# A change to a kernel

A Trainium2 kernel in raw Bass. Each change is traced through the code before it is run; then its result is given, and at the end why.

## The inputs

From the reference program:

~~~python
kernel_name = 'mk_gnn_resnorm_d4_gnn_r32_1eed57'
~~~

The reference program's inputs, by name, type and shape:

~~~text
x: float32 [50000, 128]
src: int32 [100000]
dst: int32 [100000]
L0_gnn_W1: float32 [128, 256]
L0_gnn_b1: float32 [256]
L0_gnn_W2: float32 [256, 128]
L0_gnn_b2: float32 [128]
L1_gnn_ws0: float32 [128, 256]
L1_gnn_wn0: float32 [128, 256]
L1_gnn_b0: float32 [256]
L1_gnn_ws1: float32 [256, 256]
L1_gnn_wn1: float32 [256, 256]
L1_gnn_b1: float32 [256]
L1_gnn_ws2: float32 [256, 128]
L1_gnn_wn2: float32 [256, 128]
L1_gnn_b2: float32 [128]
L2_gnn_W_msg: float32 [128, 128]
L2_gnn_b_msg: float32 [128]
L2_gnn_W_att: float32 [256, 1]
L2_gnn_b_att: float32 [1]
L2_gnn_W_ih: float32 [384, 128]
L2_gnn_b_ih: float32 [384]
L2_gnn_W_hh: float32 [384, 128]
L2_gnn_b_hh: float32 [384]
L2_gnn_gamma: float32 [128]
L2_gnn_beta: float32 [128]
L3_gnn_W_neigh: float32 [128, 128]
L3_gnn_b_neigh: float32 [128]
L3_gnn_W_self: float32 [128, 128]
L3_gnn_b_self: float32 [128]
~~~

## The kernel

This version passes the check below. Parts that the changes do not touch are left out, as marked.

~~~python
import math
from contextlib import ExitStack
import concourse.bass as bass
from concourse import mybir
F32 = mybir.dt.float32
F32R = mybir.dt.float32r
BF16 = mybir.dt.bfloat16
I32 = mybir.dt.int32
U32 = mybir.dt.uint32
ALU = mybir.AluOpType
ACT = mybir.ActivationFunctionType
AX_X = mybir.AxisListType.X
P = 128
# ... lines 14 to 17 left out
BLK = 4
GRP = BLK * P
T = -(-NODES // GRP)
NPAD = T * GRP
LAST = NODES - (T - 1) * GRP
LASTP = LAST // BLK
SG = 4
SGN = SG * GRP
NSG = -(-T // SG)
KL = 5
K = 1 + SG * (KL - 1)
SLOTS = NSG * K
CELLS_ALL = NSG * SG * KL
# ... lines 31 to 33 left out
EC = -(-EDGES // P)
TAIL = EDGES - (P - 1) * EC
FULL = EDGES // (P * P)
LEFT = EDGES - FULL * P * P
LEAD = 4
CW = 800
PER = GRP // P * 2
COLS = CW // PER
OFFS = 6
# ... lines 43 to 50 stand in the diff
PADV = 2000000
MW = D + 4
KEEP = 4
# ... lines 54 to 83 left out
PIECES = ((0, 6), (6, 14), (14, 24), (24, 36), (36, 50), (50, 64), (64, 82), (82, T))
# ... lines 85 to 119 left out
def group_of(table, t, b=BLK):
    v = table.rearrange("(t p b) f -> t p (b f)", p=P, b=b)
    return v[bass.ds(t, 1)].rearrange("o p f -> (o p) f")
def slab_of(table, t):
    return table[bass.ds(t, 1)].rearrange("o p f -> (o p) f")
def build_program(nc, x, src, dst, w1, b1, w2, b2, ws0, wn0, sb0, ws1, wn1, sb1, ws2, wn2, sb2,
# ... lines 126 to 133 left out
    t_x0 = dram("t_x0", (2 * NPAD, D))
# ... lines 135 to 157 left out
    inv_n = sb("inv_n", [P, T * BLK])
    selfinv_n = sb("selfinv_n", [P, T * BLK])
    iota = sb("iota", [P, GRP])
    ident = sb("ident", [P, P])
# ... lines 162 to 196 left out
    bank = [top.enter_context(nc.psum_tensor(f"bank{i}", [P, 512], F32)) for i in range(8)]
# ... lines 198 to 208 left out
        def sem(self, name):
            self.own_sems.append(nc.alloc_semaphore(f"{self.name}_{name}"))
            return self.own_sems[-1]
# ... lines 212 to 238 left out
    def sort_and_scale():
        with ExitStack() as ctx:
            ph = Phase(ctx, "so")
            tmp, sem = ph.tile, ph.sem
            BL = FULL + 1
# ... lines 244 to 280 stand in the diff
            parted, started, ready = sem("parted"), sem("started"), sem("ready")
            picked, moved, judged, judgement = sem("picked"), sem("moved"), sem("judged"), sem("judgement")
            cummed, shifted, counted, rooted, inverted = (sem("cummed"), sem("shifted"), sem("counted"),
                                                          sem("rooted"), sem("inverted"))
            flipped, copied, kept_d = sem("flipped"), sem("copied"), sem("kept_d")
            loaded, scaled, stored = ph.sems("loaded", AHEAD), sem("scaled"), ph.sems("stored", AHEAD)
# ... lines 287 to 290 left out
            def by_block(tile):
                return tile[:, :].rearrange("p (j i) -> p j i", i=PER)
            def spread(small):
                return small[:, 0:COLS].rearrange("p (j o) -> p j o", o=1).broadcast_to([P, COLS, PER])
            def by_group(tile):
                return tile[:, :].rearrange("p (t b) -> p t b", b=BLK)
            @block.gpsimd
            def _(pool):
                pool.iota(idxi[:, :], pattern=[[1, GRP]], base=0, channel_multiplier=0).then_inc(made, 1)
                pool.iota(e_i[:, :], pattern=[[P, CW]], base=-LEAD * P, channel_multiplier=1).then_inc(made, 1)
                pool.iota(bound_i[:, :].rearrange("p (j i) -> p j i", i=PER), pattern=[[GRP, COLS], [0, PER]],
# ... lines 302 to 308 stand in the diff
                pool.memset(corner[:, :], 0.0).then_inc(made, 1)
                for k in range(KL):
                    pool.memset(low[:, k:k + 1], float(LOW[k])).then_inc(made, 1)
# ... lines 312 to 331 stand in the diff
                rest = LEFT // P
                for tile, e, off in ((si, src, 0), (di, dst, 0), (ni, dst, 1)):
                    sp.dma_start(tile[:, 0:FULL, :], e[off:off + many].rearrange("(b q p) -> q b p", q=P, p=P))\
                      .then_inc(got, 16)
                    sp.dma_start(tile[0:rest, FULL, :],
                                 e[off + many:off + many + rest * P].rearrange("(q p) -> q p", p=P))\
# ... lines 338 to 351 stand in the diff
                        load_rows(t - 2 + AHEAD)
                sp.wait_ge(copied, 2)
                sp.dma_start(dinv_d, rows[0]).then_inc(kept_d, 16)
# ... lines 355 to 358 left out
            @block.tensor
            def _(pe):
                pe.wait_ge(made, MADE)
# ... lines 362 to 374 stand in the diff
                    pe.matmul(bank[2 + n][:, :], zeros[:, 0:P], zeros[:, :], start=True, stop=False,
                              skip_group_check=True)
                pe.wait_ge(parted, 1)
                pe.matmul(bank[0][:, 0:COLS], ones[:, :], part[:, :], start=True, stop=True).then_inc(started, 1)
# ... lines 379 to 414 left out
                pe.matmul(bank[0][:, 0:5], ones[:, :], seen[:, :], start=True, stop=True).then_inc(judgement, 1)
                pe.wait_ge(inverted, len(PIECES))
                for i, tile in enumerate((dinv_n, inv_n)):
                    for k in range(BLK):
                        last = pe.transpose(bank[2 + i][0:T, k * P:(k + 1) * P], by_group(tile)[:, :, k], ident[:, :])
# ... lines 420 to 426 stand in the diff
                    act.wait_ge(counted, i + 1)
                    a, b = PIECES[i]
                    act.activation(root[:, a:b, :], root[:, a:b, :], ACT.Sqrt).then_inc(rooted, 1)
                take_root(0)
                for t in range(T):
# ... lines 432 to 434 left out
                    act.wait_ge(loaded[t % AHEAD], t // AHEAD * 16 + 16)
# ... lines 436 to 444 left out
            def _(dve):
                steps = [0]
                def then(ins):
                    steps[0] += 1
                    ins.then_inc(chain, 1)
                    dve.wait_ge(chain, steps[0])
                flat = [t[:, :, :].rearrange("p b i -> p (b i)") for t in (si, di, ni, sf, df, nf, ends)]
                si_, di_, ni_, sf_, df_, nf_, ends_ = flat
                coded_, scrap_ = (t.rearrange("p b i -> p (b i)") for t in (coded, scrap))
# ... lines 454 to 457 left out
                dve.memset(bm_r[:, :, :], 0.0).then_inc(padded, 1)
                dve.memset(d_t[:, 0:LEAD], float(PADV))
# ... lines 460 to 526 stand in the diff
                then(dve.tensor_tensor(more[:, :], start[:, 2:COLS + 2], start[:, 1:COLS + 1], ALU.subtract))
                dve.tensor_tensor(by_block(a), by_block(above), spread(here), ALU.mult)
                then(dve.tensor_scalar(more[:, :], more[:, :], -float(GRP), 0.0, ALU.add, ALU.max))
                v = base[:, 1:COLS + 1].rearrange("p (g r) -> p g r", r=SG)
                w = more[:, :].rearrange("p (g r) -> p g r", r=SG)
                dve.tensor_tensor(by_block(c), by_block(rank), spread(start), ALU.subtract)
                then(dve.tensor_copy(v[:, :, 1], w[:, :, 0]))
                dve.tensor_tensor(c[:, :], c[:, :], a[:, :], ALU.subtract)
                then(dve.tensor_tensor(v[:, :, 2], v[:, :, 1], w[:, :, 1], ALU.add))
                then(dve.tensor_tensor(v[:, :, 3], v[:, :, 2], w[:, :, 2], ALU.add))
                dve.tensor_scalar(over[:, :], c[:, :], float(GRP), None, ALU.is_ge)
# ... lines 538 to 569 stand in the diff
                def upward(n, m):
                    return iota[:, 0:m].rearrange("p (o i) -> p o i", o=1).broadcast_to([P, n, m])
                def lay_values(j):
                    if j >= 2:
# ... lines 574 to 584 stand in the diff
                    dve.wait_ge(moved, LAST_ROUND[i] + 1)
                    t0, t1 = PIECES[i]
                    at = t0 * BLK % 256 * 2
# ... lines 588 to 593 stand in the diff
                def count_nodes(i):
                    dve.wait_ge(shifted, i + 1)
                    t0, t1 = PIECES[i]
                    dve.tensor_tensor(deg[:, t0:t1, 1:BLK], cum[:, t0 + 1:t1 + 1, 1:BLK],
# ... lines 598 to 612 stand in the diff
                    dve.tensor_tensor(parts[n % PARTS][:, :, 0:m],
                                      spot[:, LEAD + n * PACK:LEAD + n * PACK + m].rearrange("p (o c) -> p o c", o=1)
                                      .broadcast_to([P, P, m]), ramp[:, :, 0:m], ALU.is_equal).then_inc(picked, 1)
                    for i in range(len(PIECES) - 1):
# ... lines 617 to 619 left out
                            count_nodes(i)
                        if n == LAST_ROUND[i] + (3 if i < 3 else 4):
# ... lines 622 to 633 stand in the diff
                then(last)
                for what, lo, hi in ((sums[0], 0, 3 * P), (sums[1], 3 * P, CELLS_ALL)):
                    v = what[:, 0:(hi - lo) * 4].rearrange("p (s f) -> p s f", f=4)
                    dve.scalar_tensor_tensor(out=near[:, lo:hi], in0=v[:, :, 3], scalar=256.0,
                                             in1=v[:, :, 2], op0=ALU.mult, op1=ALU.add)
# ... lines 639 to 656 stand in the diff
                    a1 = 1 + r * (KL - 1)
                    dve.tensor_copy(placed(idx)[:, :, a1:a1 + KL - 1], by_four(node)[:, :, r, 0:KL - 1])
                    last = dve.tensor_copy(placed(dcol)[:, :, a1:a1 + KL - 1], by_four(near)[:, :, r, 0:KL - 1])
                then(last)
                then(dve.scalar_tensor_tensor(out=filled[:, :], in0=near[:, :], scalar=0.0, in1=filled[:, :],
                                              op0=ALU.is_ge, op1=ALU.mult))
                dve.tensor_reduce(seen[:, 3:4], filled[:, :], AX_X, ALU.add)
                then(dve.tensor_tensor(by_four(near)[:, :, :, KL - 1], by_four(near)[:, :, :, KL - 1],
                                       apart[:, :].rearrange("p (o r) -> p o r", o=1).broadcast_to([P, NSG, SG]),
                                       ALU.add))
                then(dve.tensor_tensor(by_four(near)[:, :, :, KL - 1], by_four(near)[:, :, :, KL - 1],
# ... lines 668 to 674 stand in the diff
                then(dve.tensor_copy(total[:, :], bank[0][:, 0:5]))
                dve.tensor_tensor(total[:, 0:1], total[:, 0:1], total[:, 1:2], ALU.add)
                dve.tensor_scalar(total[:, 4:5], total[:, 4:5], float(NODES), None, ALU.not_equal)
                dve.tensor_scalar(total[:, 3:4], total[:, 3:4], float(EDGES - NODES), None, ALU.not_equal)
# ... lines 679 to 702 left out
    class EdgeRows:
        def __init__(self, ph, table, width, split=False):
# ... lines 705 to 713 left out
            self.gathered = ph.sems("rows_gathered", 2 * SG)
# ... lines 715 to 892 left out
    def load(sp, q, to, what, loaded, free=None, slots=2):
        if free is not None and not (isinstance(q.t, int) and q.t < slots):
            wait_for(sp, free, q.t - (slots - 1))
        sp.dma_start(to, what).then_inc(loaded, 16)
    def store(sp, q, to, what, made, stored):
        wait_for(sp, made, q.t + 1)
        sp.dma_start(to, what).then_inc(stored[q.d % len(stored)], 16)
    def all_stored(sp, *stored):
        for sems in stored:
            for u, sem in enumerate(sems):
# ... lines 903 to 913 left out
    def general_slots():
        with ExitStack() as ctx:
            ph = Phase(ctx, "gs")
            row, spot = ph.tile("row", [P, SLOTS], I32), ph.tile("spot", [P, 1], I32)
            spot_f = ph.tile("spot_f", [P, 1])
            made, link = ph.sem("made"), ph.sem("link")
            block = ctx.enter_context(nc.Block())
            def by_slot(tile):
                return tile[:, :].rearrange("p (g k) -> p g k", k=K)
            @block.gpsimd
            def _(pool):
                pool.iota(by_slot(row)[:, :, 0:1], pattern=[[0, NSG], [0, 1]], base=0, channel_multiplier=1)\
                    .then_inc(made, 1)
                pool.iota(by_slot(row)[:, :, 1:K], pattern=[[SGN, NSG], [P, K - 1]], base=0,
                          channel_multiplier=1).then_inc(made, 1)
                pool.iota(spot[:, :], pattern=[[0, 1]], base=0, channel_multiplier=1).then_inc(made, 1)
            @block.vector
            def _(dve):
                dve.wait_ge(made, 3)
# ... lines 933 to 941 left out
                dve.memset(spot[:, :], 0).then_inc(link, 1)
                dve.wait_ge(link, 2)
    summed_for = []
    def general_sums(table, width, kind="rows"):
        JUNK = NPAD + P
        sums = sums_by_width[width]
        with ExitStack() as ctx:
            ph = Phase(ctx, f"sums{len(summed_for)}")
            summed_for.append(table)
            si, di = ph.tile("src", [P, EC], I32), ph.tile("dst", [P, EC], I32)
# ... lines 952 to 957 left out
            same, scrap = ph.tile("same", [P, P]), ph.tile("scrap", [P, P])
# ... lines 959 to 961 left out
            part = ph.tile("part", [P, width])
            degs = ph.tile("degs", [P, T, BLK])
            made, filled, got, link = ph.sem("made"), ph.sem("filled"), ph.sem("got"), ph.sem("link")
            spread, matched, gathered = ph.sem("spread"), ph.sem("matched"), ph.sem("gathered")
            aimed, weighed, summed = ph.sem("aimed"), ph.sem("weighed"), ph.sem("summed")
            parted, added, copied = ph.sem("parted"), ph.sem("added"), ph.sem("copied")
# ... lines 968 to 971 left out
            def _(sp):
                sp.wait_ge(filled, 1)
# ... lines 974 to 982 left out
                sp.dma_start(sums[NPAD:NPAD + P, 0:width], zero[:, 0:width]).then_inc(copied, 16)
                sp.dma_start(sums[JUNK:JUNK + P, 0:width], zero[:, 0:width]).then_inc(copied, 16)
                moves = T + 2
                if kind != "ones":
                    sp.dma_start(table[NPAD:2 * NPAD, :], table[0:NPAD, :]).then_inc(copied, 16)
# ... lines 988 to 998 left out
                else:
                    sp.wait_ge(copied, 16 * moves)
                    sp.dma_start(table[0:NPAD, :], sums[0:NPAD, 0:width]).then_inc(copied, 16)
                    sp.wait_ge(copied, 16 * (moves + 1))
            @block.gpsimd
            def _(pool):
                pool.iota(jrow[:, :], pattern=[[0, 1]], base=JUNK, channel_multiplier=1).then_inc(made, 1)
                pool.iota(nowhere[:, :], pattern=[[0, EC]], base=NPAD, channel_multiplier=1).then_inc(made, 1)
                pool.memset(before[:, :], 0.0).then_inc(made, 1)
                pool.memset(ones[:, :], 1.0).then_inc(made, 1)
                pool.memset(rows[:, :], 1.0 if kind == "ones" else 0.0).then_inc(made, 1)
                pool.memset(theirs[:, :], 0.0).then_inc(made, 1)
                pool.wait_ge(made, 6)
                pool.affine_select(out=before[:, :], in_=before[:, :], compare_op=ALU.is_ge, fill=1.0,
                                   base=0, pattern=[[1, P]], channel_multiplier=-1).then_inc(made, 1)
                pool.wait_ge(copied, 16 * (T + (3 if kind != "ones" else 2)))
                with pool.Fori(0, EC) as c:
                    wait_for(pool, aimed, c + 1)
                    if gathers:
                        pool.indirect_dma_start(
                            out=rows[:, :], out_offset=None, in_=table[0:NPAD, :],
                            in_offset=bass.IndirectOffsetOnAxis(ap=s_now[:, :], axis=0),
                            bounds_check=NPAD - 1, oob_is_err=False).then_inc(gathered, 16)
                    if gathers == 2:
                        pool.indirect_dma_start(
                            out=theirs[:, :], out_offset=None, in_=table[0:NPAD, :],
                            in_offset=bass.IndirectOffsetOnAxis(ap=d_now[:, :], axis=0),
                            bounds_check=NPAD - 1, oob_is_err=False).then_inc(gathered, 16)
                    wait_for(pool, parted, c + 1)
                    pool.indirect_dma_start(
                        out=sums, out_offset=bass.IndirectOffsetOnAxis(ap=to_now[:, :], axis=0),
                        in_=part[:, :], in_offset=None, compute_op=ALU.add).then_inc(added, 16)
            @block.tensor
            def _(pe):
                pe.wait_ge(made, 7)
# ... lines 1034 to 1047 left out
            def _(dve):
                dve.memset(zero[:, :], 0.0).then_inc(link, 1)
                dve.memset(si[:, :], NOWHERE)
                dve.wait_ge(made, 7)
                dve.tensor_copy(di[:, :], nowhere[:, :]).then_inc(link, 1)
                dve.tensor_copy(junk[:, :], jrow[:, :]).then_inc(link, 1)
                dve.wait_ge(link, 3)
                dve.memset(ahead[:, :], 0.0).then_inc(filled, 1)
                dve.wait_ge(got, 64)
                links = 7 + (3 if gathers == 2 else 0)
                with dve.Fori(0, EC) as c:
                    at = [0]
                    def then(ins):
                        at[0] += 1
                        ins.then_inc(link, 1)
                        dve.wait_ge(link, c * links + (3 + at[0]))
# ... lines 1064 to 1086 left out
                    dve.memset(scrap[:, 0:1], 0.0).then_inc(weighed, 1)
                    dve.wait_ge(summed, c + 1)
                    dve.tensor_copy(part[:, :], bank[1][:, 0:width]).then_inc(parted, 1)
    def scale_degrees():
        with ExitStack() as ctx:
            ph = Phase(ctx, "scl")
            deg = ph.tile("deg", [T, GRP])
# ... lines 1094 to 1096 left out
            got, rooted, made = ph.sem("got"), ph.sem("rooted"), ph.sem("made")
            turned, kept, link = ph.sem("turned"), ph.sem("kept"), ph.sem("link")
            block = ctx.enter_context(nc.Block())
            @block.sync
            def _(sp):
                sp.dma_start(deg[:, :], deg_d).then_inc(got, 16)
                sp.wait_ge(made, 2)
                sp.dma_start(dinv_d, root[:, :]).then_inc(kept, 16)
                sp.dma_start(inv_d, b[:, :]).then_inc(kept, 16)
                sp.wait_ge(kept, 32)
# ... lines 1107 to 1111 left out
            def _(pe):
                pe.wait_ge(made, 2)
# ... lines 1114 to 1117 left out
                last.then_inc(turned, 1)
            @block.vector
            def _(dve):
                steps = [0]
                def then(ins):
                    steps[0] += 1
                    ins.then_inc(link, 1)
                    dve.wait_ge(link, steps[0])
                dve.wait_ge(got, 16)
                dve.tensor_scalar(a[:, :], deg[:, :], 1.0, None, ALU.add).then_inc(rooted, 1)
# ... lines 1128 to 1133 left out
                dve.memset(bn_mv[:, :], 0.0).then_inc(made, 2)
                dve.wait_ge(turned, 1)
# ... lines 1136 to 1142 left out
    def scale_x():
        with ExitStack() as ctx:
            ph = Phase(ctx, "sx")
            xin, xout = ph.pair("in", [P, GRP], n=4), ph.pair("out", [P, GRP], n=4)
# ... lines 1147 to 1173 left out
    def gcn_first():
        with ExitStack() as ctx:
            ph = Phase(ctx, "g1")
            e = EdgeRows(ph, t_x0, D, split=True)
            own_rows, xin = ph.pair("own", [P, GRP]), ph.pair("x", [P, GRP])
# ... lines 1179 to 1277 left out
    def gcn_second():
        with ExitStack() as ctx:
# ... lines 1280 to 1284 left out
            held, turned = ph.sem("held"), ph.sem("turned")
# ... lines 1286 to 1301 left out
            def _(pe):
# ... lines 1303 to 1307 left out
                def turn(q):
# ... lines 1309 to 1314 left out
                    last.then_inc(turned, 1)
# ... lines 1316 to 1325 left out
            def _(act):
                def hold(q):
                    act.wait_ge(e.summed, q.t + 1)
                    if not is_first(q.t):
                        act.wait_ge(turned, q.t - 1)
# ... lines 1331 to 1450 left out
    def sage_second():
        with ExitStack() as ctx:
# ... lines 1453 to 1455 left out
            xin = ph.pair("x", [P, GRP])
# ... lines 1457 to 1462 left out
            kept, added, rested = ph.sem("kept"), ph.sem("added"), ph.sem("rested")
# ... lines 1464 to 1575 left out
    def sage_third():
        with ExitStack() as ctx:
# ... lines 1578 to 1582 left out
            loaded, added, turned = ph.sems("loaded"), ph.sem("added"), ph.sem("turned")
# ... lines 1584 to 1698 left out
    def attend(kept):
        XS = 8
# ... lines 1701 to 1875 left out
    def batch_normed(kept):
        XS = 8
        with ExitStack() as ctx:
            ph = Phase(ctx, "bn")
            ln = PairedLayerNorm(ph)
            hin, xin = ph.pair("h", [P, GRP], n=XS), ph.pair("x", [P, GRP], n=XS)
            y, xout = ph.pair("y", [P, GRP], n=4), ph.pair("xout", [P, GRP], n=4)
            loaded_h, loaded_x = ph.sems("loaded_h", XS), ph.sems("loaded_x", XS)
            scaled, turned, stored = ph.sem("scaled"), ph.sem("turned"), ph.sems("stored", 4)
# ... lines 1885 to 2033 left out
    with top:
# ... lines 2035 to 2049 left out
        with nc.sbuf_tensor("kept", [P, -(-T // KEEP) * GRP], F32) as kept:
# ... lines 2051 to 2077 left out
~~~

## The check

Each version is built for the chip and then run in the instruction-level simulator with its race detector on. The run must end, and the outputs must be finite and agree with the reference within bounds. A version can fail by a data race, a semaphore race, a deadlock, NaN or inf, wrong values, a read of memory that it has not written, or a refusal by the build. The simulator fills memory that was never written with NaN and refuses most reads of bytes that still belong to an earlier tile. The race detector takes semaphore waits and drains, with what follows from them, as order. Queue order serves between TensorE's matmuls and transposes, except in the row-tile case below; on another engine it does not order a compute instruction's write after an earlier compute instruction's read, whatever the distance. It also counts as data races, when nothing orders them, two engines on one PSUM bank and 32-partition quadrant, reads included; two matmuls from different row tiles of one tiling mode into one bank and quadrant; and two Pool instructions in which different Q7 cores both read or both write the same 16 partitions, the cores being counted from each operand's start partition. A wait on an engine's compute instruction covers its earlier compute instructions. Most reads of SBUF or PSUM bytes last written under another tensor's name are refused, padding included.

## Change 1, to the kernel above

~~~diff
--- before.py
+++ after.py
@@ -43,8 +43,13 @@
 CELLS = 2 * BLK
 PACK = 16
 PIECE = 8 * PACK
-AHEAD = 11
+AHEAD = 29
+FRESH = 10
+SPENT = 12
 FAR = 1e6
+MID = 195
+JUDGE_ROUND = 2
+JUDGED_AT = 3
 PARTS = 3
 SELF = 1 << 22
 NOWHERE = 1 << 20
@@ -244,37 +249,47 @@
             si, di, ni = (tmp(n, [P, BL, P], I32) for n in ("src_i", "dst_i", "next_i"))
             sf, df, nf = (tmp(n, [P, BL, P]) for n in ("src_f", "dst_f", "next_f"))
             ends = tmp("ends", [P, BL, P])
-            coded, scrap = (t[:, :, :].bitcast(F32) for t in (si, di))
+            coded, scrap = (t[:, :, :].bitcast(F32) for t in (ni, di))
             seen, total = tmp("seen", [P, 5]), tmp("total", [P, 5])
             ones, zeros = tmp("ones", [P, P]), tmp("zeros", [P, 512], BF16)
             below, corner = tmp("below", [P, P]), tmp("corner", [P, P])
             idxi = tmp("iota_i", [P, GRP], I32)
             shift_i = tmp("shift_i", [P, PER], I32)
             e_f, bound, shift = tmp("edge_f", [P, CW]), tmp("bound", [P, CW]), tmp("shift", [P, PER])
+            since = tmp("since", [P, CW])
+            far_iota = tmp("far_iota", [P, CELLS])
             low, width, apart = tmp("low", [P, KL]), tmp("width", [P, KL]), tmp("apart", [P, SG])
             s_t, d_t = tmp("src_t", [P, CW]), tmp("dst_t", [P, CW])
             loop, d, rank = tmp("loop", [P, CW]), tmp("d", [P, CW]), tmp("rank", [P, CW])
             i1, i2, i3 = (tmp(f"int{i}", [P, CW], I32) for i in range(3))
-            e_i, bound_i, cell_i = i1, i2, i3
+            e_i, bound_i, since_i = i1, i2, i3
             a, b, c = (tmp(f"a{i}", [P, CW]) for i in range(3))
+            high_i, rest_i = c[:, :].bitcast(I32), tmp("rest_i", [P, CW], I32)
             above, over = tmp("above", [P, CW]), tmp("over", [P, CW])
             part, start = tmp("part", [P, COLS]), tmp("start", [P, COLS + 2])
             here, more, step = (tmp(n, [P, COLS]) for n in ("here", "more", "step"))
             base = tmp("base", [P, COLS + 1])
-            quad, cell = tmp("quad", [P, CW]), tmp("cell", [P, CW])
+            cell = tmp("cell", [P, CW])
             slot = e_f
             spot, ramp = tmp("spot", [P, CW], BF16), tmp("ramp", [P, P, PACK], BF16)
-            pack = [s_t, tmp("pack", [P, CW])]
+            pack, pack_e = [s_t, tmp("pack", [P, CW])], rest_i[:, :].bitcast(F32)
             hot, lit = tmp("hot", [P, PIECE, OFFS]), tmp("lit", [P, PIECE, CELLS])
             value = [tmp(f"value{u}", [P, PIECE, OFFS, 2]) for u in range(2)]
             count = [tmp(f"count{u}", [P, PIECE, CELLS]) for u in range(2)]
             parts = [tmp(f"parts{u}", [P, P, PACK], BF16) for u in range(PARTS)]
             filled, node, near = (tmp(n, [P, CELLS_ALL]) for n in ("filled", "node", "near"))
             spare = tmp("spare", [P, NSG])
+            lows_i = node[:, :].bitcast(I32)
             cum = tmp("cum", [P, T + 1, BLK])
             deg, root = tmp("deg", [P, T, BLK]), tmp("root", [P, T, BLK])
             rows = [t[:, :, :, :].rearrange("p c o f -> p (c o f)")[0:T, 0:GRP] for t in value]
-            xin = [tmp(f"x{u}", [P, GRP]) for u in range(AHEAD)]
+            spent = [t[:, 0:GRP] for t in (d, rank, a, b, c, above, over, loop, bound, since)] +\
+                    [t[:, 0:GRP].bitcast(F32) for t in (i1, i2)]
+            told = [t[:, :, :].rearrange("p b i -> p (b i)")[:, 0:GRP] for t in (sf, df, nf, ends)] +\
+                   [t[:, :, :].rearrange("p b i -> p (b i)")[:, 0:GRP].bitcast(F32) for t in (si, di, ni)]
+            xin = [tmp(f"x{u}", [P, GRP])[:, :] for u in range(FRESH)] + spent + told
+            assert len(spent) == SPENT and len(xin) == AHEAD
+            freed = sem("freed")
             made, padded, got, weighted = sem("made"), sem("padded"), sem("got"), sem("weights")
             chain, cast, marked = sem("chain"), sem("cast"), sem("marked")
             turned, kept, zeroed = sem("turned"), sem("kept"), sem("zeroed")
@@ -302,7 +317,14 @@
                           base=0, channel_multiplier=0).then_inc(made, 1)
                 pool.iota(shift_i[:, :], pattern=[[KL, PER]], base=24 - KL * LEAD, channel_multiplier=0)\
                     .then_inc(made, 1)
-                pool.iota(cell_i[:, :], pattern=[[1, CW]], base=20 - LEAD, channel_multiplier=0).then_inc(made, 1)
+                pool.iota(since_i[:, :].rearrange("p (j i) -> p j i", i=PER), pattern=[[GRP, COLS], [P, PER]],
+                          base=1 - GRP, channel_multiplier=1).then_inc(made, 1)
+                pool.iota(high_i.rearrange("p (k i) -> p k i", i=4), pattern=[[2, CW // 4], [0, 4]],
+                          base=-2 - MID, channel_multiplier=0).then_inc(made, 1)
+                pool.iota(rest_i[:, :].rearrange("p (k i) -> p k i", i=4), pattern=[[0, CW // 4], [P, 4]],
+                          base=-256, channel_multiplier=1).then_inc(made, 1)
+                pool.iota(lows_i.rearrange("p (g k) -> p g k", k=KL), pattern=[[GRP, CELLS_ALL // KL], [0, KL]],
+                          base=256, channel_multiplier=0).then_inc(made, 1)
                 pool.memset(zeros[:, :], 0.0).then_inc(made, 1)
                 pool.memset(ident[:, :], 0.0).then_inc(made, 1)
                 pool.memset(below[:, :], 0.0).then_inc(made, 1)
@@ -312,20 +334,20 @@
                     pool.memset(width[:, k:k + 1], float(WIDE[k])).then_inc(made, 1)
                 for r in range(SG):
                     pool.memset(apart[:, r:r + 1], float(SPARE * r + 1)).then_inc(made, 1)
-                pool.wait_ge(made, 9 + 2 * KL + SG)
+                pool.wait_ge(made, 12 + 2 * KL + SG)
                 for tile, base in ((ident, 0), (below, 1), (corner, 1 - P)):
                     pool.affine_select(out=tile[:, :], in_=tile[:, :], compare_op=ALU.not_equal, fill=1.0,
                                        base=base, pattern=[[-1, P]], channel_multiplier=1).then_inc(made, 1)
-            MADE = 12 + 2 * KL + SG
+            MADE = 15 + 2 * KL + SG
             @block.sync
             def _(sp):
                 def load_rows(t):
                     if t == T - 1:
-                        sp.dma_start(xin[t % AHEAD][0:LASTP, :],
+                        sp.dma_start(xin[t % AHEAD][0:LASTP],
                                      x[(T - 1) * GRP:NODES, :].rearrange("(p b) f -> p (b f)", b=BLK))\
                           .then_inc(loaded[t % AHEAD], 16)
                     else:
-                        sp.dma_start(xin[t % AHEAD][:, :], group_of(x[0:(T - 1) * GRP, :], t))\
+                        sp.dma_start(xin[t % AHEAD], group_of(x[0:(T - 1) * GRP, :], t))\
                           .then_inc(loaded[t % AHEAD], 16)
                 sp.wait_ge(padded, 2)
                 many = FULL * P * P
@@ -338,14 +360,21 @@
                       .then_inc(got, 16)
                     sp.dma_start(tile[rest:rest + 1, FULL, 0:LEFT - rest * P - off],
                                  e[off + many + rest * P:EDGES].rearrange("(o p) -> o p", o=1)).then_inc(got, 16)
-                for t in range(AHEAD):
+                for t in range(FRESH):
                     load_rows(t)
                 sp.wait_ge(padded, 4)
                 for to, what in loads:
                     sp.dma_start(to, what, allow_slow_non_contiguous=True).then_inc(weighted, 16)
+                sp.wait_ge(freed, 1)
+                for t in range(FRESH, FRESH + SPENT):
+                    load_rows(t)
                 for t in range(T):
+                    if t == JUDGED_AT:
+                        sp.wait_ge(freed, 2)
+                        for n in range(FRESH + SPENT, AHEAD):
+                            load_rows(n)
                     sp.wait_ge(scaled, t + 1)
-                    sp.dma_start(group_of(t_x0[0:NPAD, :], t), xin[t % AHEAD][:, :])\
+                    sp.dma_start(group_of(t_x0[0:NPAD, :], t), xin[t % AHEAD])\
                       .then_inc(stored[t % AHEAD], 16)
                     if 0 <= t - 2 < T - AHEAD:
                         sp.wait_ge(stored[(t - 2) % AHEAD], (t - 2) // AHEAD * 16 + 16)
@@ -362,13 +391,13 @@
                 for n in range(4):
                     pe.matmul(bank[4 + n][:, :], zeros[:, 0:P], zeros[:, :], start=True, stop=False,
                               skip_group_check=True)
+                pe.wait_ge(marked, 1)
+                for n in range(BL):
+                    last = pe.transpose(bank[2 + n // 4][:, n % 4 * P:(n % 4 + 1) * P], coded[:, n, :], ident[:, :])
+                last.then_inc(turned, 1)
                 pe.wait_ge(cast, 1)
                 for n in range(BL):
                     last = pe.transpose(bank[n // 4][:, n % 4 * P:(n % 4 + 1) * P], sf[:, n, :], ident[:, :])
-                last.then_inc(turned, 1)
-                pe.wait_ge(marked, 1)
-                for n in range(BL):
-                    last = pe.transpose(bank[2 + n // 4][:, n % 4 * P:(n % 4 + 1) * P], coded[:, n, :], ident[:, :])
                 last.then_inc(turned, 1)
                 pe.wait_ge(kept, 4)
                 for n in range(2):
@@ -420,7 +449,7 @@
                 last.then_inc(flipped, 1)
             @block.scalar
             def _(act):
-                act.wait_ge(turned, 1)
+                act.wait_ge(turned, 2)
                 act.activation(s_t[:, LEAD:LEAD + 512], bank[0][:, :], ACT.Copy).then_inc(kept, 1)
                 act.activation(s_t[:, LEAD + 512:CW], bank[1][:, 0:CW - LEAD - 512], ACT.Copy).then_inc(kept, 1)
                 def take_root(i):
@@ -460,67 +489,44 @@
                 dve.memset(s_t[:, 0:LEAD], 0.0)
                 dve.memset(start[:, :], 0.0)
                 dve.memset(base[:, :], 0.0)
-                dve.memset(cum[:, 0:1, :], 256.0)
+                dve.memset(cum[:, 0:1, :], -257.0 - 256.0 * MID)
                 dve.memset(ln_eps[:, :], LN_EPS)
                 then(dve.memset(ones[:, :], 1.0))
                 dve.wait_ge(made, MADE)
                 dve.tensor_copy(iota[:, :], idxi[:, :])
                 dve.tensor_copy(e_f[:, :], e_i[:, :])
                 dve.tensor_copy(bound[:, :], bound_i[:, :])
-                dve.tensor_scalar(cell_i[:, :], cell_i[:, :], 3, 2, ALU.logical_shift_right, ALU.logical_shift_left)
                 then(dve.tensor_scalar(shift_i[:, :], shift_i[:, :], 3, None, ALU.logical_shift_right))
-                dve.tensor_copy(cell[:, :], cell_i[:, :])
+                dve.tensor_copy(since[:, :], since_i[:, :])
                 then(dve.tensor_copy(shift[:, :], shift_i[:, :]))
-                dve.tensor_scalar(cell[:, :], cell[:, :], -1.0, 12.0 - FAR, ALU.mult, ALU.add)
+                dve.tensor_scalar(far_iota[:, :], iota[:, 0:CELLS], FAR, None, ALU.add)
                 then(dve.tensor_scalar(shift[:, :], shift[:, :], -1.0, 1.0, ALU.mult, ALU.add))
                 dve.tensor_copy(ramp[:, :, :], iota[:, 0:P].rearrange("p (i o) -> p i o", o=1)
                                 .broadcast_to([P, P, PACK]))
                 dve.wait_ge(got, 16 * 9)
                 dve.tensor_copy(df_, di_)
                 then(dve.tensor_copy(nf_, ni_))
+                then(dve.tensor_tensor(ends_, df_, nf_, ALU.not_equal))
+                dve.scalar_tensor_tensor(out=coded_, in0=ends_, scalar=float(SELF), in1=df_,
+                                         op0=ALU.mult, op1=ALU.add).then_inc(marked, 1)
                 dve.tensor_copy(sf_, si_).then_inc(cast, 1)
-                then(dve.tensor_tensor(ends_, df_, nf_, ALU.not_equal))
-                dve.scalar_tensor_tensor(out=coded_, in0=ends_, scalar=-float(SELF), in1=df_,
-                                         op0=ALU.mult, op1=ALU.add).then_inc(marked, 1)
-                dve.wait_ge(turned, 2)
+                dve.tensor_copy(a[:, :], high_i)
+                then(dve.tensor_copy(b[:, :], rest_i[:, :]))
+                then(dve.tensor_scalar(i2[:, :], b[:, :].bitcast(I32), 16, None, ALU.logical_shift_right))
+                then(dve.tensor_tensor(rest_i[:, :], i2[:, :], a[:, :].bitcast(I32), ALU.bitwise_or))
+                dve.wait_ge(turned, 1)
                 dve.tensor_copy(d_t[:, LEAD:LEAD + 512], bank[2][:, :]).then_inc(kept, 1)
                 then(dve.tensor_copy(d_t[:, LEAD + 512:CW], bank[3][:, 0:CW - LEAD - 512]))
-                then(dve.tensor_scalar(loop[:, :], d_t[:, :], 0.0, None, ALU.is_lt))
-                then(dve.scalar_tensor_tensor(out=d[:, :], in0=loop[:, :], scalar=float(SELF), in1=d_t[:, :],
+                dve.tensor_scalar(loop[:, :], d_t[:, :], float(SELF), None, ALU.is_ge).then_inc(kept, 1)
+                then(dve.scalar_tensor_tensor(out=a[:, :], in0=d_t[:, :], scalar=float(1 - SELF), in1=bound[:, :],
+                                              op0=ALU.add, op1=ALU.is_equal))
+                then(dve.tensor_tensor(a[:, :], a[:, :], since[:, :], ALU.mult))
+                dve.tensor_reduce(part[:, :], by_block(a), AX_X, ALU.add).then_inc(parted, 1)
+                dve.tensor_tensor(rank[:, :], e_f[:, :], d_t[:, :], ALU.subtract)
+                then(dve.scalar_tensor_tensor(out=d[:, :], in0=loop[:, :], scalar=-float(SELF), in1=d_t[:, :],
                                               op0=ALU.mult, op1=ALU.add))
-                dve.tensor_tensor(rank[:, :], e_f[:, :], d[:, :], ALU.subtract)
-                then(dve.tensor_copy(i1[:, :], d[:, :]))
-                dve.tensor_scalar(i2[:, :], i1[:, :], 2, None, ALU.logical_shift_right)
-                dve.tensor_scalar(i3[:, :], i1[:, :], BLK - 1, None, ALU.bitwise_and)
-                then(dve.tensor_scalar(i1[:, :], i1[:, :], GRP - 1, None, ALU.bitwise_and))
-                dve.tensor_copy(quad[:, :], i2[:, :])
-                dve.tensor_copy(b[:, :], i3[:, :])
-                then(dve.tensor_copy(a[:, :], i1[:, :]))
-                dve.tensor_tensor(cell[:, :], cell[:, :], b[:, :], ALU.add)
-                then(dve.scalar_tensor_tensor(out=a[:, :], in0=a[:, :], scalar=float(GRP - 1), in1=loop[:, :],
-                                              op0=ALU.is_equal, op1=ALU.mult))
-                then(dve.tensor_tensor(a[:, :], a[:, :], rank[:, :], ALU.mult))
-                dve.tensor_reduce(part[:, :], by_block(a), AX_X, ALU.add).then_inc(parted, 1)
-                dve.tensor_tensor(above[:, :], d[:, :], bound[:, :], ALU.is_ge).then_inc(kept, 1)
-                dve.wait_ge(kept, 4)
-                then(dve.scalar_tensor_tensor(out=c[:, :], in0=above[:, :], scalar=-float(GRP), in1=d[:, :],
-                                              op0=ALU.mult, op1=ALU.add))
-                then(dve.scalar_tensor_tensor(out=c[:, :], in0=c[:, :], scalar=float(GRP), in1=bound[:, :],
-                                              op0=ALU.add, op1=ALU.subtract))
-                then(dve.tensor_tensor(a[:, :], rank[:, :], c[:, :], ALU.subtract))
-                then(dve.tensor_tensor(a[:, :], a[:, :], loop[:, :], ALU.mult))
-                then(dve.tensor_tensor(c[:, :], c[:, :], a[:, :], ALU.add))
-                then(dve.tensor_scalar(c[:, :], c[:, :], 0.0, 65000.0, ALU.max, ALU.min))
-                for n, what in enumerate((s_t, c)):
-                    then(dve.tensor_copy(i1[:, :], what[:, :]))
-                    dve.tensor_scalar(i2[:, :], i1[:, :], 8, None, ALU.logical_shift_right)
-                    then(dve.tensor_scalar(i3[:, :], i1[:, :], 255, None, ALU.bitwise_and))
-                    dve.tensor_copy(a[:, :], i2[:, :])
-                    then(dve.tensor_copy(b[:, :], i3[:, :]))
-                    dve.tensor_scalar(a[:, :], a[:, :], 1.0, None, ALU.add)
-                    then(dve.tensor_scalar(i2[:, :], b[:, :].bitcast(I32), 16, None, ALU.logical_shift_right))
-                    then(dve.tensor_tensor(pack[n][:, :].bitcast(I32), i2[:, :], a[:, :].bitcast(I32),
-                                           ALU.bitwise_or))
+                dve.tensor_tensor(above[:, :], d[:, :], bound[:, :], ALU.is_ge)
+                then(dve.tensor_copy(i1[:, :], d_t[:, :]))
                 dve.wait_ge(started, 1)
                 then(dve.tensor_copy(start[:, 1:COLS + 1], bank[0][:, 0:COLS]))
                 dve.tensor_tensor(here[:, :], start[:, 1:COLS + 1], start[:, 0:COLS], ALU.subtract)
@@ -538,32 +544,40 @@
                 then(dve.tensor_tensor(step[:, :], base[:, 1:COLS + 1], base[:, 0:COLS], ALU.subtract))
                 then(dve.tensor_tensor(by_block(b), by_block(above), spread(step), ALU.mult))
                 then(dve.tensor_tensor(by_block(b), by_block(b), spread(base), ALU.add))
-                then(dve.scalar_tensor_tensor(out=b[:, :], in0=b[:, :], scalar=-float(GRP), in1=over[:, :],
-                                              op0=ALU.add, op1=ALU.mult))
+                dve.tensor_scalar(i2[:, :], i1[:, :], 2, None, ALU.logical_shift_right)
+                then(dve.tensor_tensor(b[:, :], b[:, :], over[:, :], ALU.mult))
+                dve.tensor_scalar(i3[:, :], i1[:, :], BLK - 1, None, ALU.bitwise_and)
                 then(dve.tensor_tensor(c[:, :], c[:, :], b[:, :], ALU.add))
-                then(dve.tensor_tensor(quad[:, :], quad[:, :], c[:, :], ALU.subtract))
-                then(dve.tensor_tensor(quad[:, :], quad[:, :], loop[:, :], ALU.mult))
-                then(dve.tensor_tensor(c[:, :], c[:, :], quad[:, :], ALU.add))
-                then(dve.tensor_copy(i1[:, :], c[:, :]))
-                dve.tensor_scalar(i2[:, :], i1[:, :], 7, None, ALU.logical_shift_right)
-                then(dve.tensor_scalar(i3[:, :], i1[:, :], P - 1, None, ALU.bitwise_and))
-                dve.tensor_copy(spot[:, :], i3[:, :])
-                then(dve.tensor_copy(a[:, :], i2[:, :]))
-                dve.scalar_tensor_tensor(out=cell[:, :], in0=a[:, :], scalar=float(BLK), in1=cell[:, :],
+                dve.tensor_copy(a[:, :], i2[:, :])
+                then(dve.tensor_copy(d[:, :], i3[:, :]))
+                dve.tensor_copy(i2[:, :], c[:, :])
+                then(dve.scalar_tensor_tensor(out=b[:, :], in0=a[:, :], scalar=float(SELF // BLK), in1=c[:, :],
+                                              op0=ALU.subtract, op1=ALU.max))
+                dve.tensor_scalar(i2[:, :], i2[:, :], 7, None, ALU.arith_shift_right)
+                then(dve.tensor_copy(i3[:, :], b[:, :]))
+                dve.tensor_copy(a[:, :], i2[:, :])
+                then(dve.tensor_scalar(i3[:, :], i3[:, :], P - 1, None, ALU.bitwise_and))
+                dve.scalar_tensor_tensor(out=by_block(b), in0=by_block(above), scalar=float(KL),
+                                         in1=shift[:, :].rearrange("p (o i) -> p o i", o=1)
+                                         .broadcast_to([P, COLS, PER]), op0=ALU.mult, op1=ALU.add)
+                then(dve.tensor_copy(spot[:, :], i3[:, :]))
+                dve.scalar_tensor_tensor(out=cell[:, :], in0=above[:, :], scalar=float(BLK), in1=d[:, :],
                                          op0=ALU.mult, op1=ALU.add)
-                then(dve.tensor_scalar(b[:, :], a[:, :], 0.0, FAR, ALU.min, ALU.mult))
-                then(dve.tensor_tensor(b[:, :], b[:, :], a[:, :], ALU.add))
-                dve.tensor_scalar(a[:, :], a[:, :], FAR, float(KL - 1), ALU.mult, ALU.add)
-                dve.scalar_tensor_tensor(out=cell[:, :], in0=loop[:, :], scalar=FAR, in1=cell[:, :],
-                                         op0=ALU.mult, op1=ALU.add)
-                then(dve.scalar_tensor_tensor(out=b[:, :], in0=above[:, :], scalar=float(KL), in1=b[:, :],
+                then(dve.tensor_tensor(slot[:, :], a[:, :], b[:, :], ALU.add))
+                then(dve.scalar_tensor_tensor(out=cell[:, :], in0=loop[:, :], scalar=FAR, in1=cell[:, :],
                                               op0=ALU.mult, op1=ALU.add))
-                then(dve.tensor_tensor(a[:, :], a[:, :], over[:, :], ALU.mult))
-                then(dve.tensor_tensor(b[:, :], b[:, :], a[:, :], ALU.add))
-                then(dve.tensor_tensor(by_block(b), by_block(b), shift[:, :].rearrange("p (o i) -> p o i", o=1)
-                                       .broadcast_to([P, COLS, PER]), ALU.add))
-                then(dve.scalar_tensor_tensor(out=slot[:, :], in0=loop[:, :], scalar=-FAR, in1=b[:, :],
-                                              op0=ALU.mult, op1=ALU.add))
+                dve.wait_ge(kept, 4)
+                then(dve.tensor_copy(i3[:, :], s_t[:, :]))
+                for n, numbers in enumerate((i3, i1)):
+                    dve.tensor_scalar(i2[:, :], numbers[:, :], 8, None, ALU.logical_shift_right)
+                    then(dve.tensor_scalar(numbers[:, :], numbers[:, :], 255, None, ALU.bitwise_and))
+                    dve.tensor_copy(a[:, :], i2[:, :])
+                    then(dve.tensor_copy(b[:, :], numbers[:, :]))
+                    dve.tensor_scalar(a[:, :], a[:, :], 1.0, None, ALU.add)
+                    then(dve.tensor_scalar(i2[:, :], b[:, :].bitcast(I32), 16, None, ALU.logical_shift_right))
+                    then(dve.tensor_tensor(pack[n][:, :].bitcast(I32), i2[:, :], a[:, :].bitcast(I32),
+                                           ALU.bitwise_or))
+                dve.memset(filled[:, 0:1], 0.0).then_inc(freed, 1)
                 def cols(tile, c0, n, m):
                     return tile[:, LEAD + c0:LEAD + c0 + n].rearrange("p (c o) -> p c o", o=1)\
                         .broadcast_to([P, n, m])
@@ -574,11 +588,13 @@
                         dve.wait_ge(moved, (j - 1) * PIECE // PACK)
                     c0, m = j * PIECE, min(PIECE, EC - j * PIECE)
                     dve.tensor_tensor(hot[:, 0:m, :], cols(slot, c0, m, OFFS), upward(m, OFFS), ALU.is_equal)
-                    then(dve.tensor_tensor(lit[:, 0:m, :], cols(cell, c0, m, CELLS), upward(m, CELLS), ALU.is_equal))
+                    then(dve.tensor_tensor(lit[:, 0:m, :], cols(cell, c0, m, CELLS),
+                                           far_iota[:, :].rearrange("p (o i) -> p o i", o=1)
+                                           .broadcast_to([P, m, CELLS]), ALU.is_equal))
                     for h in range(2):
                         dve.tensor_tensor(value[j % 2][:, 0:m, :, h], hot[:, 0:m, :], cols(pack[h], c0, m, OFFS),
                                           ALU.mult)
-                    then(dve.tensor_tensor(count[j % 2][:, 0:m, :], lit[:, 0:m, :], cols(pack[1], c0, m, CELLS),
+                    then(dve.tensor_tensor(count[j % 2][:, 0:m, :], lit[:, 0:m, :], cols(pack_e, c0, m, CELLS),
                                            ALU.mult))
                     dve.memset(filled[:, 0:1], 0.0).then_inc(ready, 1)
                 def add_ranks(i):
@@ -588,6 +604,7 @@
                     v = bank[2 + t0 * BLK // 256][:, at:at + (t1 - t0) * BLK * 2]\
                         .rearrange("p (t b f) -> p t b f", b=BLK, f=2)
                     here = cum[:, t0 + 1:t1 + 1, :]
+                    dve.tensor_scalar(by_group(inv_n)[:, t0:t1, :], v[:, :, :, 1], 0.0, None, ALU.not_equal)
                     then(dve.tensor_copy(here, v[:, :, :, 1]))
                     dve.scalar_tensor_tensor(out=here, in0=here, scalar=256.0, in1=v[:, :, :, 0],
                                              op0=ALU.mult, op1=ALU.add).then_inc(cummed, 1)
@@ -598,15 +615,29 @@
                                       cum[:, t0 + 1:t1 + 1, 0:BLK - 1], ALU.subtract)
                     then(dve.tensor_tensor(deg[:, t0:t1, 0], cum[:, t0 + 1:t1 + 1, 0], bank[1][:, t0:t1],
                                            ALU.subtract))
-                    then(dve.tensor_scalar(deg[:, t0:t1, :], deg[:, t0:t1, :], 1.0, 1.0, ALU.add, ALU.max))
+                    then(dve.tensor_scalar(deg[:, t0:t1, :], deg[:, t0:t1, :], 1.0, None, ALU.max))
                     dve.tensor_scalar(root[:, t0:t1, :], deg[:, t0:t1, :], 1.0, None, ALU.add).then_inc(counted, 1)
                 def invert_roots(i):
                     dve.wait_ge(rooted, i + 1)
                     t0, t1 = PIECES[i]
                     dve.reciprocal(by_group(dinv_n)[:, t0:t1, :], root[:, t0:t1, :]).then_inc(inverted, 1)
+                def by_slot(tile):
+                    return tile[:, :].rearrange("p (g k) -> p g k", k=KL)
+                def table(tile):
+                    return tile[:, :].rearrange("p (o k) -> p o k", o=1).broadcast_to([P, CELLS_ALL // KL, KL])
+                def judge_order():
+                    dve.tensor_reduce(seen[:, 2:3], ends_, AX_X, ALU.add)
+                    then(dve.tensor_tensor(scrap_, sf_, df_, ALU.not_equal))
+                    then(dve.tensor_tensor(scrap_, scrap_, ends_, ALU.mult))
+                    then(dve.tensor_reduce(seen[:, 1:2], scrap_, AX_X, ALU.add))
+                    then(dve.tensor_tensor(scrap_, nf_, df_, ALU.is_lt))
+                    then(dve.tensor_reduce(seen[:, 0:1], scrap_, AX_X, ALU.add))
+                    dve.memset(filled[:, 0:1], 0.0).then_inc(freed, 1)
                 for n in range(ROUNDS):
                     if n * PACK % PIECE == 0:
                         lay_values(n * PACK // PIECE)
+                    if n == JUDGE_ROUND:
+                        judge_order()
                     if n >= PARTS:
                         dve.wait_ge(moved, n - PARTS + 1)
                     m = min(PACK, EC - n * PACK)
@@ -622,12 +653,9 @@
                             invert_roots(i)
                 add_ranks(len(PIECES) - 1)
                 count_nodes(len(PIECES) - 1)
-                dve.tensor_reduce(seen[:, 2:3], ends_, AX_X, ALU.add)
-                then(dve.tensor_tensor(scrap_, sf_, df_, ALU.not_equal))
-                then(dve.tensor_tensor(scrap_, scrap_, ends_, ALU.mult))
-                then(dve.tensor_reduce(seen[:, 1:2], scrap_, AX_X, ALU.add))
-                then(dve.tensor_tensor(scrap_, nf_, df_, ALU.is_lt))
-                then(dve.tensor_reduce(seen[:, 0:1], scrap_, AX_X, ALU.add))
+                lows = lit[:, :, :].rearrange("p c o -> p (c o)")[:, 0:CELLS_ALL]
+                dve.tensor_copy(lows, lows_i)
+                then(dve.tensor_tensor(by_slot(lows), by_slot(lows), table(low), ALU.add))
                 sums = [t[:, :, :, :].rearrange("p c o f -> p (c o f)")[:, 0:3 * 4 * P] for t in value]
                 for n in range(4):
                     last = dve.tensor_copy(sums[n // 3][:, n % 3 * 4 * P:(n % 3 + 1) * 4 * P], bank[4 + n][:, :])
@@ -639,18 +667,13 @@
                     last = dve.scalar_tensor_tensor(out=node[:, lo:hi], in0=v[:, :, 1], scalar=256.0,
                                                     in1=v[:, :, 0], op0=ALU.mult, op1=ALU.add)
                 then(last)
-                def by_slot(tile):
-                    return tile[:, :].rearrange("p (g k) -> p g k", k=KL)
                 def by_four(tile):
                     return tile[:, :].rearrange("p (g r k) -> p g r k", r=SG, k=KL)
                 def placed(tile):
                     return tile[:, :].rearrange("p (g k) -> p g k", k=K)
-                def table(tile):
-                    return tile[:, :].rearrange("p (o k) -> p o k", o=1).broadcast_to([P, CELLS_ALL // KL, KL])
-                dve.tensor_scalar(near[:, :], near[:, :], 256.0, None, ALU.subtract)
+                dve.tensor_tensor(near[:, :], near[:, :], lows, ALU.subtract)
                 then(dve.tensor_scalar(node[:, :], node[:, :], 256.0, 0.0, ALU.subtract, ALU.max))
-                dve.tensor_reduce(spare[:, :], by_four(node)[:, :, :, KL - 1], AX_X, ALU.add)
-                then(dve.tensor_tensor(by_slot(near), by_slot(near), table(low), ALU.subtract))
+                then(dve.tensor_reduce(spare[:, :], by_four(node)[:, :, :, KL - 1], AX_X, ALU.add))
                 dve.tensor_copy(placed(idx)[:, :, 0], spare[:, :])
                 dve.tensor_tensor(by_slot(filled), by_slot(near), table(width), ALU.is_lt)
                 for r in range(SG):
@@ -668,7 +691,6 @@
                                        by_four(filled)[:, :, :, KL - 1], ALU.mult))
                 then(dve.tensor_reduce(spare[:, :], by_four(near)[:, :, :, KL - 1], AX_X, ALU.add))
                 dve.tensor_scalar(placed(dcol)[:, :, 0], spare[:, :], 1.0, None, ALU.subtract)
-                then(dve.tensor_scalar(by_group(inv_n), cum[:, 1:T + 1, :], 0.0, None, ALU.is_gt))
                 dve.tensor_reduce(seen[:, 4:5], inv_n[:, :], AX_X, ALU.add)\
                    .then_inc(judged, 1)
                 dve.wait_ge(judgement, 1)
~~~

### Trace

1. Hunks in order.
   - Constants: `AHEAD` 11 to 29, with `FRESH`, `SPENT`, `MID`, `JUDGE_ROUND`, `JUDGED_AT`.
   - Tiles: `coded` moves from `si` to `ni`; `since`, `far_iota`, `rest_i` are added and `quad` goes; `high_i` views `c`, `lows_i` views `node`; `xin` is 10 tiles, 12 `spent` views and 7 `told` views; `freed` is new.
   - Pool: `cell_i` iota becomes `since_i`, three iotas are added, `MADE` grows by 3.
   - SP: loads in three batches gated by `freed`.
   - PE: `coded` is transposed before `sf`. ACT waits `turned` 2.
   - DVE: slot, cell and pack arithmetic rewritten; `pack_e`; `inv_n` written in `add_ranks`; `deg` without +1; `judge_order` at round 2; `lows` in `lit`.

2. Pool counts. Incs before the wait: eight iotas plus the four other incs give 12, then `2 * KL + SG`, matching `12 + 2 * KL + SG`; three selects give 15. `lows_i` is written under `node`, `high_i` under `c`, both read later through the same names. `high_i` follows the creation of `c`, and `lows_i` that of `node`. Closed.

3. Do PE, ACT and DVE deadlock or mix up `turned`? DVE issues `marked` and `cast` before `dve.wait_ge(turned, 1)`. PE alone increments `turned`, `coded` first, so 1 means banks 2 and 3 are filled; `sf` then goes to banks 0 and 1 while DVE reads banks 2 and 3, so no bank is shared. ACT at 2 gives two `kept`; DVE gives two, at the first `d_t` copy and at `loop`, whose preceding `then` covers the bank 3 read. PE at `kept` 4 may zero banks 2 and 3 and reuse bank 0. DVE's `parted` needs no ACT result; `started` follows. No cycle.

4. DVE hazards in the rewritten part. `a <- high_i` and `b <- rest_i` are followed by a chain wait, so the later write of `c`, and of `rest_i`, comes after those reads. `i2` was `bound_i`, read before an earlier `then`. The `loop` read in `d` follows `then(...)` of `a`; a wait on a later instruction covers it. `i2[:] <- c` is issued after `then(dve.tensor_copy(d...` which covers `a <- i2`. `by_block(b)` is overwritten after `then(dve.tensor_copy(i3...`. In the pack loop each `i2`, `a`, `b` rewrite has a chain wait behind the last reader. The Trainium skill warns that the drain alone leaves a same-engine read-after-write unsafe; every such pair here has a wait.

5. Is `pack_e` numerically right? For column c and k=c//4, hi = 2k-197 and lo = 128(c%4)+p-256. So 256hi+lo = 128c+p-768-256*195 = e-256-256*195, since e = 128c-512+p. The seed of `cum` is e=-1: -257-256*195, as written. hi runs -197 to 201, lo -256 to 255: both exact in bf16. hi is odd, so `not_equal` 0 detects presence. A negative `b` shifted right: the skill states logical shifts are exact on the raw lane, so the upper half becomes zeros and the OR is clean. 0 times a negative pack is -0.0, which compares equal to zero.

6. Does `deg` keep its meaning? Before, rank = e-d differed by (edges - 1), hence +1; now e differences equal the edges including the self edge. A pad node gives 0 minus its predecessor: negative after a last node with e above 50176, otherwise zero after another pad, both lifted to 1. The MID centring fits about 800 columns, near 100000 edges. Pad rows are not counted nodes in any case.

7. Slots. `since` = 512j+128i+p-511 equals e-d for d = 512j-1, and the match `d_t + 1 - SELF == bound` selects only that loop edge. For loops `rank` carries -SELF, so `over` is 0 and `a` is about -32768: no slot matches. Non-loops: c>>7 gives 0..3; over edges c+base in 512..639 give 4 = KL-1, where the former form subtracted GRP and added KL-1. `b` = max(d/4 - 2^20, c) is d/4 for loops, c otherwise. Lead pads (2000000) get large negative slots. Cell = 4*above + (d&3) + FAR for loops; the former window was 4*(t-j+1), equal for t in {j-1, j}. Non-loop cells stay below 8, away from `far_iota`. Overflowed groups are no longer thrown to FAR, but these need data that the fast path could not place before either.

8. `pack[1]` now holds global d: hi = d//256+1, below 256 for about 50000 nodes. A loop's hi is not bf16 exact, yet its pattern is finite and meets `hot` = 0. `near` minus (512g+256+low) equals the old local value; empty cells give a negative and fail `is_ge` 0. `lows` takes 500 of `lit`'s 1024 columns, written before the read and after the last `count` wait; `lows_i` is read before `node` is rewritten, with chain waits between.

9. Can a DMA hit live `spent` bytes? The first `freed` memset follows the last pack's `then`. Later printed DVE code reads `slot` (e_f), `cell`, `spot`, `s_t`, `pack`, `rest_i`, `far_iota`; none is in `spent`. `i3` is not in the list. Closed by `dve.memset(filled[:, 0:1], 0.0).then_inc(freed, 1)` and `sp.wait_ge(freed, 1)`.

10. `told`: `ni` is read by PE until `turned` 1, `sf` until `turned` 2, which DVE knows through ACT's `kept` before `freed`. `df`, `nf`, `ends`, `scrap` (di) have their last printed use in `judge_order`, ending in a `then` before the inc. Lines 679 to 702 are left out and are not guessed at. `seen` columns 0 to 4 are all still written.

11. SP loop. t=0..2 store slots 0..2; t=2 reloads row 29 into slot 0 after `stored[0]` reaches 16; t=3 waits `freed` 2, then loads 22..28. DVE goes from `freed` 1 to round 2 without a wait on another engine. The last condition `t - 2 < T - AHEAD` gives exactly 29..97. One `loaded` semaphore per slot keeps counts apart. No cycle.

12. `inv_n` in `add_ranks` reads the bank after the same `moved` wait and before `cummed`, inside the window the existing copy used. PE's left-out lines bound that window. All pieces cover 0..T, so the final reduction reads written bytes, ordered by many chain waits; shapes are (t1-t0, 4) on both sides, with one PSUM input.

13. Space: `since`, `rest_i` and `far_iota` add about 6.4 KB, `quad` and one x tile give back 5.2 KB: about 1.2 KB more, total not printed. Semaphores grow by 37 in this phase.

14. No fault follows from the printed lines. The riskiest access is the DMA into the `told` views, `sf` among them; `dve.wait_ge(kept, 4)` ahead of `freed`, with `sp.wait_ge(freed, 2)`, closes it. Remaining doubt lies in left-out uses of the reused tiles and in the unseen space total. The forecast is that the check passes.

Verdict before the run: it passes the check (chance of passing: 80 in 100).

### Result

The version failed with a data race.

~~~text
RaceCondition: Single-core race (core 0)
READ(so_lit) without proper synchronization with prior op WRITE(so_lit) which is DVE instruction #249, but this READ is only synchronized with DVE instructions through #247.
Prior Instruction I-3231 : DVE TensorCopy out=[dt.float32@so_lit_set:[[1024, 128], [1, 500]]] in=[dt.int32@so_node_set:[[500, 128], [1, 500]]] 
Current Instruction I-3232 : DVE TensorTensor out=[dt.float32@so_lit_set:[[1024, 128], [1, 500]]] in=[dt.float32@so_lit_set:[[1024, 128], [1, 500]], dt.float32@so_low_set:[[5, 128], [0, 100], [1, 5]]] op=AluOpType.add  update:S[so_chain]++1
  F
~~~

## Trying a fix

The message names a read of `so_lit` by TensorTensor I-3232 after TensorCopy I-3231, DVE instruction #249, wrote it; the reader is synchronized only through #247. These are the two new `lows` lines. `dve.tensor_copy(lows, lows_i)` converts into 500 columns of `lit` and raises no `chain` count. The following `tensor_tensor` adds `low` in place, so it reads `lows` at once. Its own `then` waits after that add, too late for the copy, and queue order does not cover a read of a fresh write. Step 8 placed chain waits around `node` but not between these two. A repair needs a wait on the copy before the add. Wrapping the copy in `then` supplies it; a wait at the later subtraction would be too late. The other printed rewritten chains show no such unwaited pair.

~~~diff
--- before.py
+++ after.py
@@ -655,5 +655,5 @@
                 count_nodes(len(PIECES) - 1)
                 lows = lit[:, :, :].rearrange("p c o -> p (c o)")[:, 0:CELLS_ALL]
-                dve.tensor_copy(lows, lows_i)
+                then(dve.tensor_copy(lows, lows_i))
                 then(dve.tensor_tensor(by_slot(lows), by_slot(lows), table(low), ALU.add))
                 sums = [t[:, :, :, :].rearrange("p c o f -> p (c o f)")[:, 0:3 * 4 * P] for t in value]
~~~

The copy now raises `chain`, and DVE waits for that count before the add reads `lows`. The helper numbers its own steps, so later waits shift with it, and no tile or semaphore is added. No cycle arises, since the copy needs only earlier work. Remaining risk: a fault hidden behind this one, in the left-out tail, the final masks or the values. The in-place mask in the pack loop follows an unwaited read, a form the passing kernel also had. Chance of passing: 87 in 100.

The patched version passed the check.

The run confirms that waiting on the copy removes the race and that the values agree with the reference; the patched version was not run on a chip. The patch cures the fault. It gives up only the unwaited issue of the add behind the copy. The reworked arithmetic, the `AHEAD` of 29 and the reused tiles all stay.

## Why change 1 failed

The deciding rule is in the Trainium skill's VectorE page: the drain does not make a same-engine read-after-write safe. Before the change there was no `lows`. The `low` table was subtracted from `near` in place, and the `then` on the `node` line stood between that subtraction and the previous write of `near`.

That page measured on trn2 an immediate successor reading the tail of the previous output stale. So a chip is exposed too: the tail of `lows` could be stale and `near` wrong. How many of these fp32 columns would be stale was not run.

The trace in hindsight. Step 8 missed the fault. Its "written before the read" holds only as the order of issue. It closed the block with "`lows_i` is read before `node` is rewritten, with chain waits between", which answers the hazard on `node` and leaves the one on `lit`. It never asked whether the in-place add may read what the copy had just written. Step 4 stated the right rule but covered only the earlier rewritten part; its "every such pair here has a wait" was not carried on to `lows`. Setting the two added lines side by side would have shown it: the first lacks `then`, and the second takes `by_slot(lows)` as input. Step 14's "No fault follows from the printed lines" was therefore false, since both lines are printed; it named the DMA into `told` as the riskiest access, passing over an unguarded adjacent pair.

To carry over. When a change adds a VectorE write and a later VectorE instruction reads the same bytes, an in-place update included, check that a wait that covers the write stands before the read: a `then` on the reader orders only what comes after the reader.
